# A change to a kernel

A Trainium2 kernel in raw Bass. Each change is traced through the code before it is run; then its result is given, and at the end why.

## The inputs

The reference program's inputs, by name, type and shape:

~~~text
x: float32 [1, 512, 512]
ctx_1024: float32 [1, 8192, 512]
itok_BxS_0_4095: int32 [1, 512]
itok_BxS2_1_4095: int32 [1, 8192]
L0_xattn_W_q: float32 [512, 512]
L0_xattn_b_q: float32 [512]
L0_xattn_W_kv: float32 [512, 1024]
L0_xattn_b_kv: float32 [1024]
L0_xattn_W_o: float32 [512, 512]
L0_xattn_b_o: float32 [512]
L0_attn_w_qkv: float32 [512, 1536]
L0_attn_w_o: float32 [512, 512]
L0_attn_log_scale: float32 [16]
L0_ffn_router_w: float32 [32, 512]
L0_ffn_router_bias: float32 [32]
L0_ffn_gate_w: float32 [32, 128, 512]
L0_ffn_up_w: float32 [32, 128, 512]
L0_ffn_down_w: float32 [32, 512, 128]
L0_ffn_sgate_w: float32 [512, 512]
L0_ffn_sup_w: float32 [512, 512]
L0_ffn_sdown_w: float32 [512, 512]
~~~

## The kernel

This version passes the check below. Parts that the changes do not touch are left out, as marked.

~~~python
import math
from contextlib import ExitStack
import concourse.bass as bass
from concourse import mybir
F32 = mybir.dt.float32
F32R = mybir.dt.float32r
I32 = mybir.dt.int32
ALU = mybir.AluOpType
ACT = mybir.ActivationFunctionType
AX = mybir.AxisListType.X
T = 512
D = 512
NKEY = 8192
NCH = 16
NE = 36
SCALE = 1.0 / math.sqrt(32.0)
EPS = 1e-5
MAGIC = 12582912.0
INV2PI = 0.15915494309189535
P2A = 6.28125
P2B = 0.0019350051879882812
P2C = 3.019915981956753e-07
HALF_PI = 1.5707963267948966
NEG = -1.0e30
class Engine:
    def __init__(self, e, sem):
        self.e, self.sem, self.n, self.seen = e, sem, 0, {}
    def wait(self, *marks):
        for m in marks:
            if m is None:
                continue
            if isinstance(m, list):
                self.wait(*m)
                continue
            sem, value = m
            if self.seen.get(id(sem), 0) < value:
                self.e.wait_ge(sem, value)
                self.seen[id(sem)] = value
    def sig(self, ins):
        self.n += 1
        ins.then_inc(self.sem, 1)
        return (self.sem, self.n)
    def last(self):
        return (self.sem, self.n) if self.n else None
class Lane:
    def __init__(self, sem):
        self.sem, self.n = sem, 0
    def dma(self, q, out, in_):
        out, in_ = (a.bitcast(F32) if a.dtype == F32R else a for a in (out, in_))
        q.e.dma_start(out, in_).then_inc(self.sem, 16)
        self.n += 16
        return (self.sem, self.n)
def build(nc, A, out):
    top = ExitStack()
    with top:
        def sem(name):
            return top.enter_context(nc.semaphore(name))
        PE = Engine(nc.tensor, sem("pe_done"))
        DV = Engine(nc.vector, sem("dve_done"))
        AC = Engine(nc.scalar, sem("act_done"))
        PL = Engine(nc.gpsimd, sem("pool_done"))
        SP = Engine(nc.sync, sem("sp_done"))
        lanes = []
        def lane(name):
            lanes.append(Lane(sem(name)))
            return lanes[-1]
        def stack():
            st = ExitStack()
            def sb(name, shape, dt=F32):
                return st.enter_context(nc.sbuf_tensor(name, shape, dt))
            return st, sb
        def barrier(but=()):
            marks = [x.last() for x in (PE, DV, AC, PL)] + [(l.sem, l.n) for l in lanes if l.n and l not in but]
            for x in (PE, DV, AC, PL, SP):
                x.wait(marks)
        def split(src, hi, lo, ready, free=None, lo_engine=None):
            AC.wait(ready, free)
            m = AC.sig(nc.scalar.copy(hi, src))
            x = lo_engine or DV
            x.wait(ready, free, m)
            return x.sig(x.e.tensor_tensor(lo, src, hi.bitcast(F32), ALU.subtract))
        def mm3(o, lh, ll, rh, rl, nk, first=True, last=True, between=None):
            for k in range(nk):
                for i, (a_, b_) in enumerate(((lh, rh), (lh, rl), (ll, rh))):
                    ins = nc.tensor.matmul(o, a_(k), b_(k), start=first and k + i == 0,
                                           stop=last and k == nk - 1 and i == 2)
                    if between and k + i < nk + 1:
                        between()
            return ins
        kscr = nc.dram_tensor("kscr", (4, NCH, 2, 128, 512), F32, kind="Internal").ap()
        vscr = nc.dram_tensor("vscr", (4, NCH, 128, 512), F32, kind="Internal").ap()
        cscr = nc.dram_tensor("cscr", (8, 2, 2, 16, 2, 512), F32, kind="Internal").ap()
        qscr = nc.dram_tensor("qscr", (4, 128, 4, 512), F32, kind="Internal").ap()
        wscr = nc.dram_tensor("wscr", (NE, 512), F32, kind="Internal").ap()
        PS = top.enter_context(nc.psum_tensor("PS", [128, 8, 512], F32))
        base, sbp = stack()
        ident = sbp("ident", [128, 128])
        cst = sbp("cst", [128, 48])
        ones = sbp("ones", [128, 32])
        X = sbp("X", [128, 4, 512])
        st6 = sbp("st6", [128, 4, 6])
        mv = sbp("mv", [128, 4, 2])
        rstd = sbp("rstd", [128, 4])
        epst = sbp("epst", [128, 1])
        hpi = sbp("hpi", [128, 1])
        l_c = lane("l_const")
        l_a = lane("l_a")
        l_b = lane("l_b")
        l_w = lane("l_w")
        t_const = l_c.dma(SP, ident[:, :], A["c_ident"])
        t_const = l_c.dma(SP, cst[:, :], A["cst"])
        t_x = l_a.dma(SP, X[:, :, :], A["x"].rearrange("o (t p) d -> p (o t) d", p=128))
        t_ones = DV.sig(nc.vector.memset(ones[:, :], 1.0))
        DV.sig(nc.vector.memset(hpi[:, :], HALF_PI))
        t_eps = DV.sig(nc.vector.memset(epst[:, :], EPS))
        def warm(n, bank):
            for i in range(n):
                nc.tensor.matmul(PS[:, bank, 0:128], ident[:, :], ident[:, :], start=True, stop=True)
        def normalize(src, xn, t, ready):
            DV.wait(ready)
            m = DV.sig(nc.vector.bn_stats(st6[:, t, :], src[:, t, :]))
            DV.wait(m)
            m = DV.sig(nc.vector.bn_aggr(mv[:, t, :], st6[:, t, :]))
            AC.wait(m, t_eps)
            m = AC.sig(nc.scalar.activation(rstd[:, t:t + 1], mv[:, t, 1:2], ACT.Sqrt, bias=epst[:, 0:1]))
            DV.wait(m)
            m = DV.sig(nc.vector.reciprocal(rstd[:, t:t + 1], rstd[:, t:t + 1]))
            DV.wait(m)
            return DV.sig(nc.vector.tensor_scalar(xn[:, t, :], src[:, t, :], mv[:, t, 0:1], rstd[:, t:t + 1],
                                                  ALU.subtract, ALU.mult))
        def transpose_tile(xn, hT, lT, t, ready):
            PE.wait(ready, t_const)
            for c in range(4):
                ins = nc.tensor.transpose(PS[:, 4 + t, c * 128:(c + 1) * 128], xn[:, t, c * 128:(c + 1) * 128], ident[:, :])
            cols = slice(t * 128, (t + 1) * 128)
            return split(PS[:, 4 + t, :].rearrange("p (c n) -> p c n", c=4), hT[:, :, cols], lT[:, :, cols], PE.sig(ins))
        def transpose_split(blk, hT, lT, ready, free=None):
            PE.wait(ready, t_const, free)
            tr = []
            for c in range(4):
                for t in range(4):
                    ins = nc.tensor.transpose(PS[:, c, t * 128:(t + 1) * 128], blk(t, c), ident[:, :])
                tr.append(PE.sig(ins))
            done = []
            for c in range(4):
                done.append(split(PS[:, c, :], hT[:, c, :], lT[:, c, :], tr[c], free))
            return done
        cross, sbc = stack()
        nm = sbc("nm", [128, 16, 4])
        R = [sbc(f"R{i}", [128, 4, 512], F32R) for i in range(4)]
        cs2 = sbc("cs2", [128, 2, 4, 512])
        two, sbt = stack()
        Wh = sbt("Wh", [128, 4, 1024], F32R)
        Wl = sbt("Wl", [128, 4, 1024], F32R)
        khd = [sbt(f"khd{i}", [128, 4, 768], F32R) for i in range(2)]
# ... lines 156 to 164 left out
        def write_parts(q, ln, parts, first=0):
            for i, p_ in enumerate(parts):
                m_ = ln.dma(q, qscr[first + i], p_[:, :, :])
            return m_
        def Qs(p_, ix, cols=slice(0, 512)):
            x_ = (Wh, Wl)[ix // 8]
            o_ = ix % 8 * 512
            return x_[p_, o_ // 1024, o_ % 1024 + cols.start:o_ % 1024 + cols.stop]
# ... lines 173 to 175 left out
        kr = [sbx(f"kr{i}", [128, 4, 512]) for i in range(2)]
# ... lines 177 to 182 left out
        wq, wk, wv, xn, qsw = y[0], vo[0], kr[1], ks, ks
# ... lines 184 to 196 left out
        m = AC.sig(nc.scalar.copy(wqh[:, :, :], wq[:, :, :]))
        PL.wait(t_wq, m)
        t_wqs = PL.sig(nc.gpsimd.tensor_tensor(wql[:, :, :], wq[:, :, :], wqh[:, :, :].bitcast(F32), ALU.subtract))
        PE.wait(t_const)
        warm(22, 7)
        t_n = [normalize(X, xn, t, t_x) for t in range(4)]
        t_q = [transpose_tile(xn, xh, xl, t, t_n[t]) for t in range(4)]
        t_wks = split(wk[:, :, :], Wh[:, :, 0:512], Wl[:, :, 0:512], t_wk)
        t_wvs = split(wv[:, :, :], Wh[:, :, 512:1024], Wl[:, :, 512:1024], t_wv, None, PL)
        DV.wait(tp, t_const)
        m = DV.sig(nc.vector.tensor_copy(ang[:, :], posi))
        DV.wait(m)
# ... lines 209 to 214 left out
        for part in (P2A, P2B, P2C):
# ... lines 216 to 219 left out
        t_ang = m
        l_t = lane("l_table")
        l_y = lane("l_y")
        SP.wait(t_wqs)
        t_y0 = l_y.dma(SP, y[0][:, :, :], A["y"][0].rearrange("p (k n) -> p k n", k=4))
        t_y0s = split(y[0][:, :, :], yh[0][:, :, :], yl[0][:, :, :], t_y0, None, PL)
        PE.wait(t_q, t_wqs)
# ... lines 227 to 233 left out
        def swap(q, ln, dst, src):
            for r in range(0, 128, 32):
                ln.dma(q, dst[r:r + 16, :, :], src[r + 16:r + 32, :, :])
                m_ = ln.dma(q, dst[r + 16:r + 32, :, :], src[r:r + 16, :, :])
            return m_
# ... lines 239 to 262 left out
        def query_parts():
            t_qs = split(qe[:, :, :], qh[:, :, :], ql[:, :, :], t_qrot)
            SP.wait(t_qs)
            return t_qs, write_parts(SP, l_q, (qh, ql))
# ... lines 267 to 276 left out
        slot, events = [0], {}
        def at_slot(n, fn, *a_):
            events.setdefault(n, []).append((fn, a_))
        def tick():
            for fn, a_ in events.pop(slot[0], []):
                fn(*a_)
            slot[0] += 1
        def load_y(c):
            if c < NCH:
                SP.wait(yhm.get(c - 1), ylm.get(c - 1))
                yin[c] = l_y.dma(SP, y[0][:, :, :], A["y"][c].rearrange("p (k n) -> p k n", k=4))
        def load_cs(c):
            if c < NCH:
                SP.wait(ropes_done.get(c - 2))
                for r in range(0, 128, 32):
                    csm[c] = l_cs[c % 2].dma(SP, cs[c % 2][r:r + 32, :, :],
                                             cscr[c // 2, c % 2].rearrange("s f t n -> (s f) t n"))
        def y_high(c, k):
            AC.wait(yin[c], k_use.get(c - 2))
            yhm[c] = AC.sig(nc.scalar.copy(yh[c % 2][:, k, :], y[0][:, k, :]))
        def y_low(c):
            PL.wait(yin[c], k_use.get(c - 2), yhm[c])
            ylm[c] = PL.sig(nc.gpsimd.tensor_tensor(yl[c % 2][:, :, :], y[0][:, :, :], yh[c % 2][:, :, :].bitcast(F32),
                                                    ALU.subtract))
            load_y(c + 1)
# ... lines 302 to 316 left out
        def key_high(c, g):
            x_ = khd[c % 2]
            AC.wait(ropes[c][g], max_last.get(c - 2), kh_out.get(c - 2))
            khm[c, g] = AC.sig(nc.scalar.copy(x_[:, g, 0:512], kr[c % 2][:, g, :]))
            DV.wait(ropes[c][g], max_last.get(c - 2))
            khd_m[c, g] = DV.sig(nc.vector.tensor_tensor(x_[:, g, 512:768], kr[c % 2][:, g, 0:256], kr[c % 2][:, g, 256:512],
                                                         ALU.subtract))
        def key_low(c):
            PL.wait(khm[c, 3], kl_out.get(c - 1))
            kl_m[c] = PL.sig(nc.gpsimd.tensor_tensor(kl[:, :, :], kr[c % 2][:, :, :], kh[c % 2][:, :, :].bitcast(F32),
                                                     ALU.subtract))
            SP.wait(khm[c, 3])
            kh_out[c] = l_ko.dma(SP, kscr[:, c, 0].rearrange("g p n -> p g n"), kh[c % 2][:, :, :])
            SP.wait(kl_m[c])
            kl_out[c] = l_ko.dma(SP, kscr[:, c, 1].rearrange("g p n -> p g n"), kl[:, :, :])
        def score_pairs(c, g, qp, which, left, right):
            for t in range(2):
                qt = 2 * qp + t
                for hd in range(4):
                    rows = slice(32 * hd, 32 * hd + 32)
                    keys = slice(256, 512) if hd // 2 == which else slice(512, 768)
                    o = PS[:, 2 * (left if hd // 2 == which else right) + hd % 2, t * 256:(t + 1) * 256]
                    ins = nc.tensor.matmul(o, qh[rows, g, qt * 128:(qt + 1) * 128], khd[c % 2][rows, g, keys],
                                           start=True, stop=True)
            return PE.sig(ins)
        def relu(i, b, m):
            AC.wait(m)
            return AC.sig(nc.scalar.activation(rel[i][:, :, :, :],
                                               PS[:, 2 * b:2 * b + 2, :].rearrange("p j (t n) -> p j t n", t=2), ACT.Relu))
        def larger(c, g, qp, hp, i, b, *marks):
            DV.wait(*marks)
            for j in range(2):
                for t in range(2):
                    m = DV.sig(nc.vector.tensor_tensor_reduce(
                        out=rel[i][:, j, t, :], in0=PS[:, 2 * b + j, t * 256:(t + 1) * 256], in1=rel[i][:, j, t, :],
                        scale=1.0, scalar=NEG, op0=ALU.add, op1=ALU.max,
                        accum_out=mpart[:, 4 * (2 * hp + j) + g, 2 * qp + t, c:c + 1]))
            return m
        def maxima_1(c, i):
            g, qp = i // 2, i % 2
            r = [(cycle[0] + j) % 3 for j in range(3)]
            PE.wait(t_qsplit, khm[c, g], khd_m[c, g], maxfree[r[0]], maxfree[r[1]])
            m = score_pairs(c, g, qp, 0, r[0], r[1])
            half[c, i] = r, relu(0, r[1], m)
        def maxima_2(c, i):
            g, qp = i // 2, i % 2
            r, t_r = half.pop((c, i))
            cycle[0] += 1
            PE.wait(maxfree[r[2]], t_r)
            max_last[c] = m = score_pairs(c, g, qp, 1, r[1], r[2])
            maxfree[r[2]] = t_l = relu(1, r[2], m)
            maxfree[r[1]] = larger(c, g, qp, 1, 0, r[1], m, t_r)
            maxfree[r[0]] = larger(c, g, qp, 0, 1, r[0], t_l)
# ... lines 370 to 375 left out
        NB = 4 * NCH
        kin, vin, qk_use, pv_use = {}, {}, {}, {}
        def load_k(n):
            if n >= NB:
                return
            g, c = n // NCH, n % NCH
            i = n % 3
            SP.wait(pv_use.get(n - 3), qk_use.get(n - 3))
            for row, part in ((0, 0), (32, 0), (64, 1)):
                kin[n] = l_k[i].dma(SP, kp[i][row:row + 32, :, :], kscr[g, c, part].rearrange("(h p) n -> p h n", h=4))
            vin[n] = l_v[i].dma(SP, vt[i], vscr[g, c].rearrange("p (j n) -> p j n", j=4))
        yin[1], yhm[0], ylm[0] = t_y1, t_y0s, t_y0s
        SP.wait(t_cscr)
        load_cs(0)
        load_cs(1)
        PE.wait(ev, t_wks, t_wvs)
        AC.wait(t_wks, t_wvs)
        def at(u, m, fn, *a_):
            at_slot(12 * u + m, fn, *a_)
        for c in range(NCH):
# ... lines 396 to 406 left out
        for c in range(NCH):
            kev[c] = []
            for u in range(8):
# ... lines 410 to 412 left out
                H, L = yh[c % 2], yl[c % 2]
# ... lines 414 to 425 left out
                if u < 4:
                    AC.wait(kl_m.get(c - 2))
                    m = AC.sig(nc.scalar.activation(kr[c % 2][:, u, :], PS[:, 6 + b, :], ACT.Identity,
                                                    bias=cst[:, 12 + u:13 + u]))
                    kev[c].append(m)
                else:
                    AC.wait(v_out.get(c - 1))
                    m = AC.sig(nc.scalar.copy(vo[0][:, :, (u - 4) * 128:(u - 3) * 128],
                                              PS[:, 6 + b, :].rearrange("p (g n) -> p g n", g=4)))
# ... lines 435 to 443 left out
        for i, w_ in enumerate((0, 1, 0)):
# ... lines 445 to 449 left out
        load_k(1)
        PL.wait(max_last[NCH - 2], kl_out[NCH - 1])
        for i in range(2):
            PL.sig(nc.gpsimd.memset(kp[i][96:97, :, :].bitcast(F32), 1.0))
# ... lines 454 to 460 left out
        P = [sb2(f"P{i}", [128, 4, 512]) for i in range(4)]
        acc = [[sb2(f"acc{g}{i}", [128, 4, 512]) for i in range(2)] for g in range(2)]
        rec = sb2("rec", [128, 512])
        on = [sb2(f"on{i}", [128, 512]) for i in range(2)]
# ... lines 465 to 467 left out
        ex = sb2("ex", [128, 4])
        for qt in range(4):
# ... lines 470 to 476 left out
        for j, x_ in enumerate((Wh, Wl)):
# ... lines 478 to 482 left out
        def pool(ins):
            m_ = PL.sig(ins)
            PL.wait(m_)
            return m_
# ... lines 487 to 498 left out
        Pfree, expm, accm = {}, {}, {}
        O, DEN = PS[:, 6, :], PS[:, 7, :]
        dfree = None
        total = NB * 4
        PE.wait(t_qst, t_qmx, t_k1, t_ones)
        accfree = [None, None]
        final = {}
        def on_pe(kt):
            return kt % 8 == 7
        def denominators(g):
            PE.wait(accm[64 * g + 62], accm[64 * g + 61])
            for i in range(2):
                for hd in range(4):
                    ins = nc.tensor.matmul(PS[32 * hd:32 * hd + 32, 7, :], ones[:, :], acc[g % 2][i][:, hd, :],
                                           start=False, stop=i == 1)
            accfree[g % 2] = final[g] = PE.sig(ins)
        def outputs(g):
            DV.wait(final[g])
            m_ = DV.sig(nc.vector.reciprocal(rec[:, :], DEN))
            DV.wait(m_, onm[g])
            free = m_
            o = on[g % 2]
            m_ = DV.sig(nc.vector.tensor_tensor(o[:, :], o[:, :], rec[:, :], ALU.mult))
            DV.wait(m_)
            m_ = DV.sig(nc.vector.tensor_scalar(o[:, :], o[:, :], cst[:, 16 + g:17 + g], None, ALU.add))
            DV.wait(m_)
            m_ = DV.sig(nc.vector.tensor_copy(R[0][:, g, :], o[:, :]))
            DV.wait(m_)
            return free, DV.sig(nc.vector.tensor_tensor(R[1][:, g, :], o[:, :], R[0][:, g, :].bitcast(F32), ALU.subtract))
        onm = {}
        def scores(p):
            s, pr = p // 2, p % 2
            n, j = s // 4, s % 4
            g = s // 64
            b = p % 3
            PE.wait(kin[n], spfree[b])
            for i in range(2):
                hd = 2 * pr + i
                ins = nc.tensor.matmul(PS[:, 2 * b + i, :], kp[n % 3][0:97, hd, j * 128:(j + 1) * 128],
                                       Qs(slice(0, 97), 4 * hd + g), start=True, stop=True)
            m = PE.sig(ins)
            if j == 3:
                qk_use[n] = m
            AC.wait(m, Pfree.get(s - 4), accm.get(s - 4))
            expm[s, pr] = spfree[b] = AC.sig(nc.scalar.activation(
                P[s % 4][:, 2 * pr:2 * pr + 2, :], PS[:, 2 * b:2 * b + 2, :], ACT.Exp, scale=SCALE))
        def add_up(s):
# ... lines 546 to 550 left out
            before = [q for q in range(s - 1, s - 5, -1) if q >= 0 and not on_pe(q)][1] if nth >= 2 else None
            DV.wait(expm[s, 0], expm[s, 1])
            if nth < 2:
                DV.wait(accfree[g % 2], t_wos if g == 1 else None)
                accm[s] = DV.sig(nc.vector.tensor_copy(a[:, :, :], P[s % 4][:, :, :]))
            else:
                DV.wait(accm[before])
                accm[s] = DV.sig(nc.vector.tensor_tensor(a[:, :, :], a[:, :, :], P[s % 4][:, :, :], ALU.add))
        def values(z):
            n, j = z // 4, z % 4
            g, kt = z // 64, z % 64
            PE.wait(vin[n], expm[z, 0], expm[z, 1])
            if kt == 0:
                PE.wait(onm.get(g - 1))
            for hd in range(4):
                ins = nc.tensor.matmul(PS[32 * hd:32 * hd + 32, 6, :], vt[n % 3][:, j, 32 * hd:32 * hd + 32],
                                       P[z % 4][:, hd, :], start=kt == 0, stop=kt == 63)
            if kt == 63:
                m = PE.sig(ins)
                AC.wait(m)
                onm[g] = AC.sig(nc.scalar.copy(on[g % 2][:, :], O))
            if on_pe(kt):
                if kt == 7:
                    PE.wait(dfree)
                for hd in range(4):
                    ins = nc.tensor.matmul(PS[32 * hd:32 * hd + 32, 7, :], ones[:, :], P[z % 4][:, hd, :],
                                           start=kt == 7, stop=False)
            Pfree[z] = pv_use[n] = PE.sig(ins)
            if j == 3:
                load_k(n + 3)
        load_k(2)
        queue, turn = [], 0
# ... lines 583 to 600 left out
        for z in queue:
            values(z)
        denominators(3)
        dfree, t_ot = outputs(3)
        PE.wait(expm[total - 1, 0], expm[total - 1, 1])
        warm(26, 0)
        barrier()
        s2.close()
        two.close()
        me, sbe = stack()
        W = [sbe(f"We{i}", [128, 1536]) for i in range(3)]
# ... lines 612 to 616 left out
        sq, sbq = stack()
        V2 = sbq("V2", [128, 4, 512])
        QK = [[sbq(f"QK{i}{w_}", [128, 4, 512], F32R) for w_ in "hl"] for i in range(2)]
        def project(extra, xn, hT, lT, between=None):
            if extra is not None:
                for qt in range(4):
                    m_ = DV.sig(nc.vector.tensor_tensor(X[:, qt, :], X[:, qt, :], extra, ALU.add))
                DV.wait(m_)
            norm, done = [], []
            for qt in range(6):
                if qt < 4:
                    PE_m = PE.sig(mm3(PS[:, qt, :], lambda k: R[0][:, k, qt * 128:(qt + 1) * 128],
                                      lambda k: R[1][:, k, qt * 128:(qt + 1) * 128],
                                      lambda k: R[2][:, k, :], lambda k: R[3][:, k, :], 4))
                    DV.wait(PE_m)
                    m_ = DV.sig(nc.vector.tensor_tensor(X[:, qt, :], X[:, qt, :], PS[:, qt, :], ALU.add))
                    norm.append(normalize(X, xn, qt, m_))
                if qt >= 4:
                    warm(6, 7)
                if qt >= 2:
                    done.append(transpose_tile(xn, hT, lT, qt - 2, norm[qt - 2]))
            return done, PE_m
        sz, sbw = stack()
        bo = W[0][:, 0:512]
        xn2 = sbw("xn2", [128, 4, 512])
        qk = [sbw(f"qk{i}", [128, 4, 512]) for i in range(2)]
        w3 = [qk[0], qk[1], V2]
        xsw = [xn2, sbw("xsw", [128, 4, 512])]
        idr = sbw("idr", [128, 128], F32R)
        onr = sbw("onr", [128, 128], F32R)
# ... lines 647 to 649 left out
        mxz = [sbw(f"mxz{i}", [128, 4, 128]) for i in range(2)]
        nmz = [sbw(f"nmz{i}", [128, 512], F32R) for i in range(2)]
        sw, sbv = stack()
        w3h = [sbv(f"w3h{i}", [128, 4, 512], F32R) for i in range(2)] + [R[2]]
        w3l = [sbv(f"w3l{i}", [128, 4, 512], F32R) for i in range(2)] + [R[3]]
        t = l_c.dma(SP, bo, A["b_o"].to_broadcast([128, 512]))
        DV.wait(t)
        t_mask = l_m.dma(SP, mask, A["c_mask"])
        l_w3 = [lane(f"l_w3{i}") for i in range(3)]
        t_w3 = [l_w3[p_].dma(SP, w3[p_][:, :, :], A["w_qkv"].rearrange("(k p) n -> p k n", p=128)[:, :, p_ * 512:(p_ + 1) * 512])
                for p_ in range(3)]
        AC.wait(t_ang2)
        m = AC.sig(nc.scalar.activation(cs2[:, 0, :, :], cs2[:, 1, :, :], ACT.Abs))
        AC.wait(m, t_eps)
        AC.sig(nc.scalar.activation(cs2[:, 1, :, :], cs2[:, 1, :, :], ACT.Sin))
        t_sin = AC.sig(nc.scalar.activation(cs2[:, 0, :, :], cs2[:, 0, :, :], ACT.Sin, scale=-1.0, bias=hpi[:, 0:1]))
        def split_w3(p_, free=None):
            return split(w3[p_][:, :, :], w3h[p_][:, :, :], w3l[p_][:, :, :], t_w3[p_], free, PL)
        t_ws = [split_w3(0)]
        t_xT, t_used = project(bo, xn2, R[0], R[1])
        t_ws += [split_w3(1), split_w3(2, t_used)]
        DV.wait(t_sin)
        t_cs2 = DV.sig(nc.vector.tensor_scalar(cs2[:, 1, :, :], cs2[:, 1, :, :], cst[:, 20:21], None, ALU.mult))
        for i in range(2):
            t_mxz = PL.sig(nc.gpsimd.memset(mxz[i][:, :, :], 0.0))
        AC.wait(t_const)
        AC.sig(nc.scalar.copy(idr[:, :], ident[:, :]))
        AC.sig(nc.scalar.activation(onr[:, :], ident[:, :], ACT.Identity, scale=0.0, bias=1.0))
# ... lines 678 to 681 left out
        def rotate(part, g):
            x, y_ = qk[part][:, g, :], xsw[part][:, g, :]
            DV.wait(evs[part][g], t_cs2, t_xT)
            a_ = DV.sig(nc.vector.stream_shuffle(y_, x, halves))
            DV.wait(a_)
            a_ = DV.sig(nc.vector.tensor_tensor(x, x, cs2[:, 0, g, :], ALU.mult))
            b_ = DV.sig(nc.vector.tensor_tensor(y_, y_, cs2[:, 1, g, :], ALU.mult))
            DV.wait(a_, b_)
            rot[part, g] = DV.sig(nc.vector.tensor_tensor(x, x, y_, ALU.add))
        def parts(part, g):
            AC.wait(rot[part, g])
            hi[part, g] = AC.sig(nc.scalar.copy(QK[part][0][:, g, :], qk[part][:, g, :]))
        def low_part(part, g):
            DV.wait(hi[part, g], rot[part, g])
            hl2[part, g] = DV.sig(nc.vector.tensor_tensor(QK[part][1][:, g, :], qk[part][:, g, :],
                                                          QK[part][0][:, g, :].bitcast(F32), ALU.subtract))
        rows = [slice(32 * hd, 32 * hd + 32) for hd in range(4)]
        mred, t_nmt, t_nmz, st_use = {}, {}, {}, {}
        pairfree = [None] * 4
        turn = [0]
        def row_maxima(g, qt, hp, b):
            w = 128 * (qt + 1)
            PE.wait(hi[0, g], hi[1, g], pairfree[b], t_mkr)
            for hd in (2 * hp, 2 * hp + 1):
                nc.tensor.matmul(PS[:, 2 * b + hd % 2, 0:w], QK[0][0][rows[hd], g, qt * 128:(qt + 1) * 128],
                                 QK[1][0][rows[hd], g, 0:w], start=True, stop=False)
            for hd in (2 * hp, 2 * hp + 1):
                ins = nc.tensor.matmul(PS[:, 2 * b + hd % 2, w - 128:w], idr[:, :], mkr[:, 0:128], start=False, stop=True)
            DV.wait(PE.sig(ins), t_nmt.get(g - 2), t_mxz)
            pairfree[b] = mred[g] = DV.sig(nc.vector.tensor_reduce(
                mxz[g % 2][:, qt, 64 * hp:64 * hp + 64:32], PS[:, 2 * b:2 * b + 2, 0:w], AX, ALU.max, negate=True))
        early = [(g, qt, hp) for g in range(2) for qt in (3, 2, 1, 0) for hp in range(2)]
        def between_values():
            if slots[0] >= 18 and slots[0] % 3 == 2 and early:
                row_maxima(*early.pop(0), turn[0] % 2)
                turn[0] += 1
            slots[0] += 1
        slots = [0]
        for part in range(3):
            PE.wait(t_ws[part], t_xT)
            evs[part] = []
            for u in range(4):
# ... lines 724 to 731 left out
                              lambda k: R[0][:, k, :], lambda k: R[1][:, k, :], 4)
                else:
                    ins = mm3(o, lambda k: R[0][:, k, u * 128:(u + 1) * 128], lambda k: R[1][:, k, u * 128:(u + 1) * 128],
                              lambda k: w3h[2][:, k, :], lambda k: w3l[2][:, k, :], 4, between=between_values)
                AC.wait(PE.sig(ins), t_ws[part])
                if part == 0:
                    ins = nc.scalar.mul(qk[0][:, u, :], o, SCALE)
# ... lines 739 to 743 left out
                    if u:
                        parts(part, u - 1)
                        low_part(part, u - 1)
                if part == 2:
                    between_values()
            if part < 2:
                parts(part, 3)
                low_part(part, 3)
        t_v = evs[2]
# ... lines 753 to 756 left out
        t_rw = l_r.dma(SP, rb[:, :], A["router_b"].to_broadcast([128, 32]))
        SP.wait(t_mkr, t_v)
        for e in range(3):
            l_e[e].dma(SP, W[e][:, :], A["w_e"][e])
# ... lines 761 to 763 left out
        rc = [sb4(f"rc{i}", [128, 512]) for i in range(2)]
        oc = [sb4(f"oc{i}", [128, 512]) for i in range(2)]
        pairfree[2], pairfree[3] = evs[2][1], evs[2][3]
        def shifts(g):
            b = 2
            PE.wait(mred[g], pairfree[b])
            for qt in range(4):
                ins = nc.tensor.transpose(PS[:, 2 * b, qt * 128:(qt + 1) * 128], mxz[g % 2][:, qt, :], ident[:, :])
            t_nmt[g] = PE.sig(ins)
            AC.wait(t_nmt[g], st_use.get(g - 2))
            pairfree[b] = t_nmz[g] = AC.sig(nc.scalar.copy(nmz[g % 2][:, :], PS[:, 2 * b, :]))
        pfree, ex2, bursts = {}, {}, []
        def scores(g, j):
            n = len(bursts)
            bursts.append((g, j))
            w = 512 - 128 * j
            bs = (0, 1)
            PE.wait(t_nmz[g], hl2[0, g], hl2[1, g], pairfree[0], pairfree[1])
            o = [PS[:, 2 * bs[hd // 2] + hd % 2, 0:w] for hd in range(4)]
            for i, (kp_, qp_) in enumerate(((0, 0), (1, 0), (0, 1))):
                for hd in range(4):
                    nc.tensor.matmul(o[hd], QK[1][kp_][rows[hd], g, j * 128:(j + 1) * 128],
                                     QK[0][qp_][rows[hd], g, 128 * j:512], start=i == 0, stop=False)
            for hd in range(4):
                nc.tensor.matmul(o[hd], onr[rows[hd], :], nmz[g % 2][rows[hd], 128 * j:512], start=False, stop=False)
            for hd in range(4):
                ins = nc.tensor.matmul(o[hd][:, 0:128], idr[:, :], mkr[:, 128:256], start=False, stop=True)
                if hd % 2:
                    st_use[g] = m = PE.sig(ins)
                    b = bs[hd // 2]
                    AC.wait(m, pfree.get(n - 3))
                    pairfree[b] = ex2[n] = AC.sig(nc.scalar.activation(
                        Pt[n % 3][:, hd - 1:hd + 1, 0:w], PS[:, 2 * b:2 * b + 2, 0:w], ACT.Exp))
        t_at, oc_free, t_wos = {}, {}, []
        def values(n):
            g, j = bursts[n]
            w = 512 - 128 * j
            PE.wait(ex2[n], oc_free.get(g - 1), pairfree[3])
            for hd in range(4):
                nc.tensor.matmul(PS[rows[hd], 6, 128 * j:512], V2[:, j, 128 * g + 32 * hd:128 * g + 32 * hd + 32],
                                 Pt[n % 3][:, hd, 0:w], start=j == 0, stop=j == 3)
            for hd in range(4):
                ins = nc.tensor.matmul(PS[rows[hd], 7, 128 * j:512], ones[:, :], Pt[n % 3][:, hd, 0:w],
                                       start=j == 0, stop=j == 3)
            pfree[n] = m = PE.sig(ins)
            if j == 3:
                AC.wait(m, t_at.get(g - 2))
                c_ = AC.sig(nc.scalar.copy(oc[g % 2][:, :], PS[:, 6, :]))
                DV.wait(m)
                r_ = DV.sig(nc.vector.reciprocal(rc[g % 2][:, :], PS[:, 7, :]))
                oc_free[g] = [c_, r_]
                DV.wait(c_, r_)
                m = DV.sig(nc.vector.tensor_tensor(oc[g % 2][:, :], oc[g % 2][:, :], rc[g % 2][:, :], ALU.mult))
                t_at[g] = split(oc[g % 2][:, :], R[0][:, g, :], R[1][:, g, :], m)
        for i, x_ in enumerate(early):
            row_maxima(*x_, i % 4 if i < len(early) - 4 else i % 3)
        shifts(0)
        late = {g: [(g + 2, qt, hp) for qt in (0, 1, 2, 3) for hp in range(2)] for g in range(2)}
        for g in range(4):
            for j in range(4):
                scores(g, j)
                n = len(bursts) - 1
                if j == 1 and g < 3:
                    shifts(g + 1)
                if g < 2:
                    row_maxima(*late[g][2 * j], 2)
                if n:
                    values(n - 1)
                if g < 2:
                    row_maxima(*late[g][2 * j + 1], 2)
                if g == 2:
                    t_wos.append(split(qk[0][:, j, :], R[2][:, j, :], R[3][:, j, :], t_wo, t_v, PL))
            if g == 2:
                t_rws = split(rw[:, :, :], rwh[:, :, :], rwl[:, :, :], t_rw)
        values(15)
        PE.wait(list(t_at.values()), t_wos)
        t_xT, _ = project(None, xn2, R[0], R[1])
        barrier(l_e)
        s4.close()
        sz.close()
# ... lines 844 to 862 left out
        def load_e(e):
            if e >= NE:
                return
            SP.wait(es.get(e - 3))
            win[e] = l_e[e % 3].dma(SP, W[e % 3][:, :], A["w_e"][e])
        def load_wb(e):
            if e >= NE:
                return
            SP.wait(hm.get(e - 3))
            wbin[e] = l_wb[e % 3].dma(SP, wb[e % 3][:, :], wscr[e:e + 1, :].to_broadcast([128, 512]))
        def split_e(e):
            if e < NE:
                es[e] = split(W[e % 3][:, :], Eh[e % 4][:, :], El[e % 4][:, :], win[e], dn.get(e - 4), PL)
        for e in range(3):
            win[e] = (l_e[e].sem, l_e[e].n)
        t_wT0 = PL.sig(nc.gpsimd.memset(wT[:, :], 1.0))
        PE.wait(t_rws, t_xT)
        m = PE.sig(mm3(PS[0:32, 0, :], lambda k: rwh[:, k, :], lambda k: rwl[:, k, :],
                       lambda k: xh3[:, k, :], lambda k: xl3[:, k, :], 4))
# ... lines 882 to 924 left out
        def weights_out():
            PE.wait(t_rp)
            for t in range(4):
                ins = nc.tensor.transpose(PS[0:32, 0, t * 128:(t + 1) * 128], rp[:, t, :], ident[:, :])
            m = PE.sig(ins)
            AC.wait(m, t_wT0)
            m = AC.sig(nc.scalar.copy(wT[0:32, :], PS[0:32, 0, :]))
            SP.wait(m)
            t_ws = l_c.dma(SP, wscr, wT[:, :])
            return t_ws
        PE.wait(t_xT)
        def weigh(e):
            x = hf_[e % 2][:, :]
            DV.wait(um[e], wbin[e])
            m_ = DV.sig(nc.vector.tensor_tensor(x, x, wb[e % 3][:, :], ALU.mult))
            hm[e] = split(x, hh[e % 2][:, :], hl_[e % 2][:, :], m_, dn.get(e - 2))
        for e in range(NE + 2):
            if e < NE:
                if e >= 1:
                    split_e(e + 1)
                H, L = Eh[e % 4], El[e % 4]
# ... lines 946 to 958 left out
                G, U = PS[:, 4 + 2 * (e % 2), :], PS[:, 5 + 2 * (e % 2), :]
# ... lines 960 to 967 left out
            if e >= 2:
                z = e - 2
                PE.wait(hm[z])
                H, L = Eh[z % 4][:, 1024:1536], El[z % 4][:, 1024:1536]
# ... lines 972 to 982 left out
        SP.wait([(l.sem, l.n) for l in lanes if l.n])
# ... lines 984 to 987 left out
INV_FREQ = None
def kernel(**inputs):
# ... lines 990 to 993 left out
    I = {k: np.asarray(v) for k, v in inputs.items()}
# ... lines 995 to 1007 left out
    cols = np.concatenate([perm, 512 + perm, 1024 + np.arange(512)])
# ... lines 1009 to 1016 left out
    cst = np.zeros((128, 48), f)
# ... lines 1018 to 1043 left out
    feed, A = {}, {}
    for name, a in ar.items():
        a = np.ascontiguousarray(a)
        feed["in_" + name] = a
        A[name] = nc.dram_tensor("in_" + name, a.shape, _mybir.dt.from_np(a.dtype), kind="ExternalInput").ap()
    out = nc.dram_tensor("out_0", (1, 512, 512), _mybir.dt.float32, kind="ExternalOutput").ap()
# ... lines 1050 to 1053 left out
~~~

## The check

Each version is built for the chip and then run in the instruction-level simulator with its race detector on. The run must end, and the outputs must be finite and agree with the reference within bounds. A version can fail by a data race, a semaphore race, a deadlock, NaN or inf, wrong values, a read of memory that it has not written, or a refusal by the build. The simulator fills memory that was never written with NaN and refuses most reads of bytes that still belong to an earlier tile.

## Change 1, to the kernel above

~~~diff
--- before.py
+++ after.py
@@ -103,6 +103,7 @@
         rstd = sbp("rstd", [128, 4])
         epst = sbp("epst", [128, 1])
         hpi = sbp("hpi", [128, 1])
+        zero = sbp("zero", [128, 1])
         l_c = lane("l_const")
         l_a = lane("l_a")
         l_b = lane("l_b")
@@ -111,6 +112,7 @@
         t_const = l_c.dma(SP, cst[:, :], A["cst"])
         t_x = l_a.dma(SP, X[:, :, :], A["x"].rearrange("o (t p) d -> p (o t) d", p=128))
         t_ones = DV.sig(nc.vector.memset(ones[:, :], 1.0))
+        DV.sig(nc.vector.memset(zero[:, :], 0.0))
         DV.sig(nc.vector.memset(hpi[:, :], HALF_PI))
         t_eps = DV.sig(nc.vector.memset(epst[:, :], EPS))
         def warm(n, bank):
@@ -149,6 +151,8 @@
         nm = sbc("nm", [128, 16, 4])
         R = [sbc(f"R{i}", [128, 4, 512], F32R) for i in range(4)]
         cs2 = sbc("cs2", [128, 2, 4, 512])
+        w3q = sbc("w3q", [128, 4, 512])
+        l_w3 = [lane(f"l_w3{i}") for i in range(3)]
         two, sbt = stack()
         Wh = sbt("Wh", [128, 4, 1024], F32R)
         Wl = sbt("Wl", [128, 4, 1024], F32R)
@@ -200,6 +204,8 @@
         PE.wait(t_const)
         warm(22, 7)
         t_n = [normalize(X, xn, t, t_x) for t in range(4)]
+        t_bo = l_c.dma(SP, kr[0][:, 0, :], A["b_o"].to_broadcast([128, 512]))
+        w_qkv = A["w_qkv"].rearrange("(k p) n -> p k n", p=128)
         t_q = [transpose_tile(xn, xh, xl, t, t_n[t]) for t in range(4)]
         t_wks = split(wk[:, :, :], Wh[:, :, 0:512], Wl[:, :, 0:512], t_wk)
         t_wvs = split(wv[:, :, :], Wh[:, :, 512:1024], Wl[:, :, 512:1024], t_wv, None, PL)
@@ -220,6 +226,9 @@
         t_ang = m
         l_t = lane("l_table")
         l_y = lane("l_y")
+        PL.wait(t_bo, t_n)
+        for t in range(4):
+            t_xb = PL.sig(nc.gpsimd.tensor_tensor(X[:, t, :], X[:, t, :], kr[0][:, 0, :], ALU.add))
         SP.wait(t_wqs)
         t_y0 = l_y.dma(SP, y[0][:, :, :], A["y"][0].rearrange("p (k n) -> p k n", k=4))
         t_y0s = split(y[0][:, :, :], yh[0][:, :, :], yl[0][:, :, :], t_y0, None, PL)
@@ -388,8 +397,9 @@
         SP.wait(t_cscr)
         load_cs(0)
         load_cs(1)
+        t_w3 = [l_w3[0].dma(SP, w3q[:, :, :], w_qkv[:, :, 0:512])]
         PE.wait(ev, t_wks, t_wvs)
-        AC.wait(t_wks, t_wvs)
+        AC.wait(t_wks, t_wvs, t_xb)
         def at(u, m, fn, *a_):
             at_slot(12 * u + m, fn, *a_)
         for c in range(NCH):
@@ -601,9 +611,64 @@
         for z in queue:
             values(z)
         denominators(3)
-        dfree, t_ot = outputs(3)
-        PE.wait(expm[total - 1, 0], expm[total - 1, 1])
-        warm(26, 0)
+        def out_product(qt, k, start, stop):
+            cols = slice(qt * 128, (qt + 1) * 128)
+            for i, (a_, w_) in enumerate(((R[0], R[2]), (R[0], R[3]), (R[1], R[2]))):
+                ins = nc.tensor.matmul(PS[:, qt, :], a_[:, k, cols], w_[:, k, :], start=start and i == 0, stop=stop and i == 2)
+            return ins
+        def out_first(ready, free):
+            PE.wait(free)
+            for k in range(3):
+                PE.wait(ready[k])
+                for qt in range(4):
+                    out_product(qt, k, k == 0, False)
+        def out_last(o, rc_, den, bias, ready):
+            pm = []
+            for qt in range(4):
+                cols = slice(qt * 128, (qt + 1) * 128)
+                DV.wait(ready)
+                m_ = DV.sig(nc.vector.reciprocal(rc_[:, cols], den[:, cols]))
+                DV.wait(m_)
+                m_ = DV.sig(nc.vector.tensor_tensor(o[:, cols], o[:, cols], rc_[:, cols], ALU.mult))
+                AC.wait(m_)
+                hi_ = AC.sig(nc.scalar.activation(R[0][:, 3, cols], o[:, cols], ACT.Identity, bias=bias))
+                DV.wait(m_, hi_)
+                m_ = DV.sig(nc.vector.scalar_tensor_tensor(R[1][:, 3, cols], o[:, cols], bias, R[0][:, 3, cols].bitcast(F32),
+                                                           ALU.add, ALU.subtract))
+                PE.wait(m_, hi_)
+                pm.append(PE.sig(out_product(qt, 3, False, True)))
+            return pm
+        def add_and_measure(pm):
+            for qt in range(4):
+                DV.wait(pm[qt])
+                m_ = DV.sig(nc.vector.tensor_tensor(X[:, qt, :], X[:, qt, :], PS[:, qt, :], ALU.add))
+                DV.wait(m_)
+                m_ = DV.sig(nc.vector.bn_stats(st6[:, qt, :], X[:, qt, :]))
+                DV.wait(m_)
+                m_ = DV.sig(nc.vector.bn_aggr(mv[:, qt, :], st6[:, qt, :]))
+            AC.wait(m_)
+            m_ = AC.sig(nc.scalar.activation(rstd[:, :], mv[:, :, 1], ACT.Sqrt, bias=epst[:, 0:1]))
+            DV.wait(m_)
+            return DV.sig(nc.vector.reciprocal(rstd[:, :], rstd[:, :]))
+        def normalized(xn, hT, lT, ready):
+            tr, done = [], []
+            for qt in range(4):
+                DV.wait(ready)
+                m_ = DV.sig(nc.vector.tensor_scalar(xn[:, qt, :], X[:, qt, :], mv[:, qt, 0:1], rstd[:, qt:qt + 1],
+                                                    ALU.subtract, ALU.mult))
+                PE.wait(m_, t_const)
+                for c in range(4):
+                    ins = nc.tensor.transpose(PS[:, 4 + qt, c * 128:(c + 1) * 128], xn[:, qt, c * 128:(c + 1) * 128], ident[:, :])
+                tr.append(PE.sig(ins))
+            for qt in range(4):
+                cols = slice(qt * 128, (qt + 1) * 128)
+                done.append(split(PS[:, 4 + qt, :].rearrange("p (c n) -> p c n", c=4), hT[:, :, cols], lT[:, :, cols], tr[qt]))
+            return done
+        out_first([t_wos, t_wos, t_ot], [expm[total - 1, 0], expm[total - 1, 1]])
+        AC.wait(onm[3])
+        AC.sig(nc.scalar.activation(ex[:, 0:1], epst[:, 0:1], ACT.Sqrt))
+        pm = out_last(on[1], rec, DEN, cst[:, 19:20], [final[3], onm[3]])
+        t_rstd = add_and_measure(pm)
         barrier()
         s2.close()
         two.close()
@@ -617,30 +682,10 @@
         sq, sbq = stack()
         V2 = sbq("V2", [128, 4, 512])
         QK = [[sbq(f"QK{i}{w_}", [128, 4, 512], F32R) for w_ in "hl"] for i in range(2)]
-        def project(extra, xn, hT, lT, between=None):
-            if extra is not None:
-                for qt in range(4):
-                    m_ = DV.sig(nc.vector.tensor_tensor(X[:, qt, :], X[:, qt, :], extra, ALU.add))
-                DV.wait(m_)
-            norm, done = [], []
-            for qt in range(6):
-                if qt < 4:
-                    PE_m = PE.sig(mm3(PS[:, qt, :], lambda k: R[0][:, k, qt * 128:(qt + 1) * 128],
-                                      lambda k: R[1][:, k, qt * 128:(qt + 1) * 128],
-                                      lambda k: R[2][:, k, :], lambda k: R[3][:, k, :], 4))
-                    DV.wait(PE_m)
-                    m_ = DV.sig(nc.vector.tensor_tensor(X[:, qt, :], X[:, qt, :], PS[:, qt, :], ALU.add))
-                    norm.append(normalize(X, xn, qt, m_))
-                if qt >= 4:
-                    warm(6, 7)
-                if qt >= 2:
-                    done.append(transpose_tile(xn, hT, lT, qt - 2, norm[qt - 2]))
-            return done, PE_m
         sz, sbw = stack()
-        bo = W[0][:, 0:512]
         xn2 = sbw("xn2", [128, 4, 512])
         qk = [sbw(f"qk{i}", [128, 4, 512]) for i in range(2)]
-        w3 = [qk[0], qk[1], V2]
+        w3 = [w3q, qk[1], V2]
         xsw = [xn2, sbw("xsw", [128, 4, 512])]
         idr = sbw("idr", [128, 128], F32R)
         onr = sbw("onr", [128, 128], F32R)
@@ -652,26 +697,28 @@
         sw, sbv = stack()
         w3h = [sbv(f"w3h{i}", [128, 4, 512], F32R) for i in range(2)] + [R[2]]
         w3l = [sbv(f"w3l{i}", [128, 4, 512], F32R) for i in range(2)] + [R[3]]
-        t = l_c.dma(SP, bo, A["b_o"].to_broadcast([128, 512]))
-        DV.wait(t)
         t_mask = l_m.dma(SP, mask, A["c_mask"])
-        l_w3 = [lane(f"l_w3{i}") for i in range(3)]
-        t_w3 = [l_w3[p_].dma(SP, w3[p_][:, :, :], A["w_qkv"].rearrange("(k p) n -> p k n", p=128)[:, :, p_ * 512:(p_ + 1) * 512])
-                for p_ in range(3)]
+        t_w3 += [l_w3[p_].dma(SP, w3[p_][:, :, :], w_qkv[:, :, p_ * 512:(p_ + 1) * 512]) for p_ in (1, 2)]
+        def w3_high(p_):
+            AC.wait(t_w3[p_])
+            return AC.sig(nc.scalar.copy(w3h[p_][:, :, :], w3[p_][:, :, :]))
+        def w3_low(p_, m_):
+            DV.wait(t_w3[p_], m_)
+            return DV.sig(nc.vector.tensor_tensor(w3l[p_][:, :, :], w3[p_][:, :, :], w3h[p_][:, :, :].bitcast(F32), ALU.subtract))
+        for i in range(2):
+            t_mxz = PL.sig(nc.gpsimd.memset(mxz[i][:, :, :], 0.0))
+        w3m = [w3_high(0)]
+        t_xT = normalized(xn2, R[0], R[1], t_rstd)
+        t_ws = [w3_low(0, w3m[0])]
         AC.wait(t_ang2)
         m = AC.sig(nc.scalar.activation(cs2[:, 0, :, :], cs2[:, 1, :, :], ACT.Abs))
         AC.wait(m, t_eps)
         AC.sig(nc.scalar.activation(cs2[:, 1, :, :], cs2[:, 1, :, :], ACT.Sin))
         t_sin = AC.sig(nc.scalar.activation(cs2[:, 0, :, :], cs2[:, 0, :, :], ACT.Sin, scale=-1.0, bias=hpi[:, 0:1]))
-        def split_w3(p_, free=None):
-            return split(w3[p_][:, :, :], w3h[p_][:, :, :], w3l[p_][:, :, :], t_w3[p_], free, PL)
-        t_ws = [split_w3(0)]
-        t_xT, t_used = project(bo, xn2, R[0], R[1])
-        t_ws += [split_w3(1), split_w3(2, t_used)]
+        w3m += [w3_high(1), w3_high(2)]
         DV.wait(t_sin)
         t_cs2 = DV.sig(nc.vector.tensor_scalar(cs2[:, 1, :, :], cs2[:, 1, :, :], cst[:, 20:21], None, ALU.mult))
-        for i in range(2):
-            t_mxz = PL.sig(nc.gpsimd.memset(mxz[i][:, :, :], 0.0))
+        t_ws += [w3_low(1, w3m[1]), w3_low(2, w3m[2])]
         AC.wait(t_const)
         AC.sig(nc.scalar.copy(idr[:, :], ident[:, :]))
         AC.sig(nc.scalar.activation(onr[:, :], ident[:, :], ACT.Identity, scale=0.0, bias=1.0))
@@ -698,7 +745,6 @@
         rows = [slice(32 * hd, 32 * hd + 32) for hd in range(4)]
         mred, t_nmt, t_nmz, st_use = {}, {}, {}, {}
         pairfree = [None] * 4
-        turn = [0]
         def row_maxima(g, qt, hp, b):
             w = 128 * (qt + 1)
             PE.wait(hi[0, g], hi[1, g], pairfree[b], t_mkr)
@@ -710,13 +756,6 @@
             DV.wait(PE.sig(ins), t_nmt.get(g - 2), t_mxz)
             pairfree[b] = mred[g] = DV.sig(nc.vector.tensor_reduce(
                 mxz[g % 2][:, qt, 64 * hp:64 * hp + 64:32], PS[:, 2 * b:2 * b + 2, 0:w], AX, ALU.max, negate=True))
-        early = [(g, qt, hp) for g in range(2) for qt in (3, 2, 1, 0) for hp in range(2)]
-        def between_values():
-            if slots[0] >= 18 and slots[0] % 3 == 2 and early:
-                row_maxima(*early.pop(0), turn[0] % 2)
-                turn[0] += 1
-            slots[0] += 1
-        slots = [0]
         for part in range(3):
             PE.wait(t_ws[part], t_xT)
             evs[part] = []
@@ -732,7 +771,7 @@
                               lambda k: R[0][:, k, :], lambda k: R[1][:, k, :], 4)
                 else:
                     ins = mm3(o, lambda k: R[0][:, k, u * 128:(u + 1) * 128], lambda k: R[1][:, k, u * 128:(u + 1) * 128],
-                              lambda k: w3h[2][:, k, :], lambda k: w3l[2][:, k, :], 4, between=between_values)
+                              lambda k: w3h[2][:, k, :], lambda k: w3l[2][:, k, :], 4)
                 AC.wait(PE.sig(ins), t_ws[part])
                 if part == 0:
                     ins = nc.scalar.mul(qk[0][:, u, :], o, SCALE)
@@ -744,8 +783,6 @@
                     if u:
                         parts(part, u - 1)
                         low_part(part, u - 1)
-                if part == 2:
-                    between_values()
             if part < 2:
                 parts(part, 3)
                 low_part(part, 3)
@@ -764,6 +801,8 @@
         rc = [sb4(f"rc{i}", [128, 512]) for i in range(2)]
         oc = [sb4(f"oc{i}", [128, 512]) for i in range(2)]
         pairfree[2], pairfree[3] = evs[2][1], evs[2][3]
+        AC.wait(t_v)
+        AC.sig(nc.scalar.activation(rstd[:, 0:1], epst[:, 0:1], ACT.Exp))
         def shifts(g):
             b = 2
             PE.wait(mred[g], pairfree[b])
@@ -794,7 +833,7 @@
                     AC.wait(m, pfree.get(n - 3))
                     pairfree[b] = ex2[n] = AC.sig(nc.scalar.activation(
                         Pt[n % 3][:, hd - 1:hd + 1, 0:w], PS[:, 2 * b:2 * b + 2, 0:w], ACT.Exp))
-        t_at, oc_free, t_wos = {}, {}, []
+        t_at, oc_free, t_wos, last_o = {}, {}, [], []
         def values(n):
             g, j = bursts[n]
             w = 512 - 128 * j
@@ -806,7 +845,11 @@
                 ins = nc.tensor.matmul(PS[rows[hd], 7, 128 * j:512], ones[:, :], Pt[n % 3][:, hd, 0:w],
                                        start=j == 0, stop=j == 3)
             pfree[n] = m = PE.sig(ins)
-            if j == 3:
+            if j == 3 and g == 3:
+                AC.wait(m, t_at.get(g - 2))
+                c_ = AC.sig(nc.scalar.copy(oc[1][:, :], PS[:, 6, :]))
+                last_o.extend([m, c_])
+            elif j == 3:
                 AC.wait(m, t_at.get(g - 2))
                 c_ = AC.sig(nc.scalar.copy(oc[g % 2][:, :], PS[:, 6, :]))
                 DV.wait(m)
@@ -815,29 +858,34 @@
                 DV.wait(c_, r_)
                 m = DV.sig(nc.vector.tensor_tensor(oc[g % 2][:, :], oc[g % 2][:, :], rc[g % 2][:, :], ALU.mult))
                 t_at[g] = split(oc[g % 2][:, :], R[0][:, g, :], R[1][:, g, :], m)
-        for i, x_ in enumerate(early):
-            row_maxima(*x_, i % 4 if i < len(early) - 4 else i % 3)
+        for i, (qt, hp) in enumerate((qt, hp) for qt in (3, 2, 1, 0) for hp in range(2)):
+            row_maxima(0, qt, hp, i % 3)
+            warm(4, 7)
         shifts(0)
-        late = {g: [(g + 2, qt, hp) for qt in (0, 1, 2, 3) for hp in range(2)] for g in range(2)}
+        rest = {g: [(g + 1, qt, hp) for qt in (3, 2, 1, 0) for hp in range(2)] for g in range(3)}
         for g in range(4):
             for j in range(4):
                 scores(g, j)
                 n = len(bursts) - 1
-                if j == 1 and g < 3:
-                    shifts(g + 1)
-                if g < 2:
-                    row_maxima(*late[g][2 * j], 2)
+                if g < 3:
+                    row_maxima(*rest[g][2 * j], 2)
                 if n:
                     values(n - 1)
-                if g < 2:
-                    row_maxima(*late[g][2 * j + 1], 2)
-                if g == 2:
+                if g < 3:
+                    row_maxima(*rest[g][2 * j + 1], 2)
+                    if j == 3:
+                        shifts(g + 1)
+                if g == 1:
                     t_wos.append(split(qk[0][:, j, :], R[2][:, j, :], R[3][:, j, :], t_wo, t_v, PL))
             if g == 2:
                 t_rws = split(rw[:, :, :], rwh[:, :, :], rwl[:, :, :], t_rw)
         values(15)
-        PE.wait(list(t_at.values()), t_wos)
-        t_xT, _ = project(None, xn2, R[0], R[1])
+        AC.sig(nc.scalar.activation(rstd[:, 0:1], epst[:, 0:1], ACT.Sqrt))
+        out_first([[t_wos, t_at[0]], t_at[1], t_at[2]], [pairfree[0], pairfree[1]])
+        pm = out_last(oc[1], rc[1], PS[:, 7, :], zero[:, 0:1], last_o)
+        t_rstd = add_and_measure(pm)
+        warm(8, 6)
+        t_xT = normalized(xn2, R[0], R[1], t_rstd)
         barrier(l_e)
         s4.close()
         sz.close()
~~~

### Trace

1. The hunks, in order.
- `zero` [128,1] in base, plus a DV memset.
- `w3q` [128,4,512], 8 KiB per partition, in `cross`; the `l_w3` lanes are created early.
- `t_bo`: an SP DMA on lane `l_c` into `kr[0][:, 0, :]`.
- PL adds b_o into X four times (`t_xb`); AC later waits `t_xb`; `w3q` is loaded early on `l_w3[0]`.
- End of the cross phase: `outputs(3)` and `warm(26, 0)` are replaced by `out_first`, `out_last` and `add_and_measure` (PS banks 0-3, 7; R, X, st6, mv, rstd).
- `project` and `bo` are removed; `w3[0]` becomes `w3q`; the w3 lows move from PL to DV; `normalized` uses banks 4-7.
- `between_values`, `early` and `turn=[0]` are removed. Eight `row_maxima(0, ...)` on pairs 0, 1, 2 now follow the part loop, each followed by `warm(4, 7)`.
- `rest` replaces `late`; the `t_wos` splits move to g == 1; a dummy Exp and a dummy Sqrt write `rstd`; the last projection uses the new helpers, with `warm(8, 6)`.

2. `zero` and `hpi`: is `zero` written before AC reads it as a bias? Its memset is signalled on DV before `t_eps`, and `normalize` has `AC.wait(m, t_eps)`. The DV semaphore is cumulative, so the write is covered.

3. `t_bo` on `l_c`: the two constant DMAs bring the lane to 32, and this one to 48. Can a `t_const` wait for 32 be met by parts of the third DMA? The Trainium skill's DMA page warns that two DMAs in flight on one semaphore can fill each other's counts. No printed line before `t_bo` makes SP wait for `t_const`; lines 184 to 196 are left out. This stays open as a possible semaphore hazard. The printed `l_ko` lane has the same form (`kh_out` and `kl_out` waited at intermediate values), so it is not certain that the check reports it.

4. X += b_o: `PL.wait(t_bo, t_n)` puts the adds after all four normalizations read X. Can AC overwrite `kr[0]` first? Chunk 0, u = 0 writes `kr[0]` on AC, and `AC.wait(t_wks, t_wvs, t_xb)` comes first. Other early uses of `kr[0]` would be in left-out lines. The X adds reach DV's later add through AC, then PE, then `pm`.

5. Space: `w3q` adds 8192 bytes per partition for three phases. Lines 164 to 196, 454 to 467 and 612 to 616 hold allocations or aliases that are not printed, so the total cannot be formed.

6. `out_first`, cross phase: it writes banks 0-3. The last score pairs are p = 510 (b = 0, banks 0, 1) and p = 511 (b = 1, banks 2, 3). `PE.wait(expm[255,0], expm[255,1])` covers both reads. For k = 0 the ready mark is `t_wos`; are R[0][:,0] and R[1][:,0] written? `outputs(0)` precedes group 3's additions on DV, and `denominators(3)` waits `accm[254]`, so the DV count includes it. k = 2 waits `t_ot`, whose last assignment is in left-out lines.

7. `out_last(on[1], rec, DEN, cst[:,19:20], ...)`: 3 % 2 = 1 and 16 + 3 = 19 agree with `outputs(3)`. Each slice goes reciprocal, wait, multiply, AC Identity with bias, `DV.wait(m_, hi_)`, subtract, `PE.wait(m_, hi_)`, three matmuls. DV reads bank 7 while PE writes banks 0-3, which are different banks. The result is o·rec + bias split into high and low, as before. All operands of `scalar_tensor_tensor` are in SBUF.

8. `add_and_measure`: bn_stats waits for the X add, bn_aggr waits for bn_stats. AC waits the last `m_`, which covers all four mv rows by count. `rstd[:, :]` and `mv[:, :, 1]` are both [128,4]. `barrier()` then orders everything before `s2.close()`.

9. `normalized` after the barrier: xn2 → transposes in banks 4-7 → AC copy → DV subtract. `tr[qt]` orders each bank's read after its write. R[0] and R[1] were last read before the barrier. `w3_high(2)` writes R[2], also read only before the barrier. `w3_low` waits `t_w3[p_], m_`. Part 1 overwrites `qk[1]` only after `t_ws[1]`, and part 2 overwrites V2 only after `t_ws[2]`. DV issues `w3_low(0)` before the sine wait, and AC needs nothing from DV there, so no cycle forms.

10. Part loop: the matmuls lose their `between` calls. The bank of `o` is in left-out lines 724 to 731. Printed lines place part 2, however: `pairfree[2], pairfree[3] = evs[2][1], evs[2][3]`. Pair b is banks 2b and 2b+1, so u = 0, 1 use banks 4, 5 and u = 2, 3 use banks 6, 7. The evacuation is on AC: `AC.wait(PE.sig(ins), t_ws[part])`. Hence `evs[2][3]` marks when AC has finished reading the last tile, bank 7 by this pairing.

11. The new early loop, first trip: i = 0 calls `row_maxima(0, 3, 0, 0)` and then `warm(4, 7)`. What has PE waited for by then? `PE.wait(hi[0, g], hi[1, g], pairfree[b], t_mkr)` with g = 0 and b = 0. `hi[0,0]` and `hi[1,0]` are AC marks of parts 0 and 1, earlier than every part 2 evacuation. `pairfree[0]` is None in the printed lines. `t_mkr` is assigned in left-out lines, but `row_maxima` used it during part 2 in the passing version, so it cannot depend on part 2's end. None of these is `evs[2][3]`.

12. `warm(4, 7)` is `nc.tensor.matmul(PS[:, bank, 0:128], ident..., start=True, stop=True)` and contains no wait. It overwrites columns 0:128 of bank 7 on all four quadrants. PE order places it after the u = 3 matmuls, but AC's copy of u = 3 starts only when those complete and runs beside PE. Do the four `row_maxima` matmuls in between order it? They only pass time. The added `AC.wait(t_v)` holds AC, not PE.

13. Do later trips wait? i = 1 uses pair 1, whose `pairfree` is None in the printed lines; i = 2 waits `evs[2][1]`, covering banks 4, 5 only. i = 3 waits `mred` from pair 0, a DV mark that does not depend on `evs[2][3]`. The wait on `pairfree[3]` stands in `values`, well after. The Trainium skill's PSUM page states that a TensorE write and a ScalarE read of one bank and quadrant together raise a collision. PE writes there with nothing between it and AC's read. Could a barrier stand in the left-out lines 753 to 763? With one, the printed `pairfree` marks and the `PE.wait(..., pairfree[3])` in `values` would be pointless, so it is unlikely.

14. The removed `project` also had `warm(6, 7)`, before `transpose_tile` for t = 2, 3. Its first call came before bank 7's t = 3 transpose, its second just before it, so it never met a reader of bank 7.

15. Remaining places. `rest` covers g = 1, 2, 3, eight items each; indices 2j and 2j+1 reach 7. All use pair 2, and `shifts(g + 1)` follows all eight and waits `mred` and `pairfree[2]`. mxz reuse waits `t_nmt.get(g - 2)`. The `t_wos` splits at g == 1 write R[2] with `t_v` as the free mark, which implies part 2's matmuls ended. The second `out_first` waits `pairfree[0]` and `pairfree[1]`, and `t_at[0..2]` exist. `last_o` is filled by `values(15)` before `out_last`. `warm(8, 6)` follows `PE.wait(m_, hi_)`, which depends on `last_o` and therefore on AC's copy of bank 6.

16. Weighing: the first fault expected is the unordered PE write of bank 7 by `warm(4, 7)` against AC's evacuation of the last value tile. The missing ordering exists on every schedule. The `l_c` count and the space sum are possible but unproven. Forecast: a data race on PSUM bank 7. The doubt lies in the unprinted bank expression and lines 753 to 763.

Verdict before the run: it fails with a data race (chance of passing: 13 in 100).

### Result

The version failed with a semaphore race.

~~~text
SemaphoreRace: SP (I-133) increments semaphore 105:l_const from 32 to 48 and is not ordered after PE (I-74)'s wait for it >= 32, which can be met by SP (I-49) (incremented it to 16), SP (I-50) (incremented it to 32) and also by SP (I-50) (incremented it to 32) and this update: on hardware the wait may pass after either.
~~~

## Trying a fix

Step 3 found this fault: `t_bo` is SP I-133, raising semaphore 105, `l_const`, from 32 to 48, and it is not ordered after PE I-74's wait for the 32 that SP I-49 and I-50 supply. The b_o load needs a lane of its own, which also frees DV's later `t_const` wait.

~~~diff
--- before.py
+++ after.py
@@ -205,5 +205,5 @@
         warm(22, 7)
         t_n = [normalize(X, xn, t, t_x) for t in range(4)]
-        t_bo = l_c.dma(SP, kr[0][:, 0, :], A["b_o"].to_broadcast([128, 512]))
+        t_bo = lane("l_bo").dma(SP, kr[0][:, 0, :], A["b_o"].to_broadcast([128, 512]))
         w_qkv = A["w_qkv"].rearrange("(k p) n -> p k n", p=128)
         t_q = [transpose_tile(xn, xh, xl, t, t_n[t]) for t in range(4)]
~~~

With its own lane the b_o load can no longer meet or disturb a wait on `l_const`, and `barrier()` still covers it because `lane` adds it to `lanes`. It costs one semaphore and no SBUF. The unordered write of bank 7 by `warm(4, 7)`, found in steps 11 to 13, is untouched and was hidden by the earlier stop, so a data race there is the likelier outcome. Chance of passing: 22 in 100.

The patched version failed with a data race.

~~~text
PsumBankConflict: PSUM bank conflict (core 0): Activation READ(PS) and the earlier PE WRITE(PS) both use PSUM bank 7, partitions 0-31, and nothing orders them: the earlier instruction is PE instruction #6124 and engine Activation is only synchronized with PE instructions through #6108. Two engines may not access one 2048-byte PSUM bank within the same 32-partition quadrant at the same time, reads included and whether or not their bytes overlap (here partitions 0-127 on PE and 0-127 on Activation): the bank is one single-ported RAM per partition and the hardware does not arbitrate. On trn2 the NEFF runs to completion and NRT reports TRAINIUM_NC_ERROR_TYPE_PSUM_COLLISION (NRT_EXEC_COMPLETED_WITH_ERR, code 1004), a colliding read can return corrupted data and a colliding Activation or DVE write is mostly dropped; measured for every pairing of a PE write, an Activation read or write and a DVE read or write in one block, clean across quadrants and across banks. Order the two with a semaphore wait, or put them on different banks. (neuron-cc's scheduler fences such pairs, in a pass concours
~~~

### A second try, on top of the first

The first fault is gone, and another that it hid now shows. Activation reads bank 7 knowing PE only through #6108, while PE #6124 has written it. From #6108, one trip of the new loop is four `row_maxima` matmuls and four from `warm(4, 7)`, so #6124 fits the end of trip two; trip three waits for `evs[2][1]`. #6108 is then likely the last matmul of part 2, u = 3, whose tile Activation copies out. Steps 11 to 13 found this. The line `warm(4, 7)` set it off. PE must wait for `pairfree[3]`, that is `evs[2][3]`, before the first warming matmul. After `row_maxima` is the latest such place and leaves that call unheld. `warm(8, 6)` already follows the copy of bank 6.

~~~diff
--- before.py
+++ after.py
@@ -861,4 +861,5 @@
         for i, (qt, hp) in enumerate((qt, hp) for qt in (3, 2, 1, 0) for hp in range(2)):
             row_maxima(0, qt, hp, i % 3)
+            PE.wait(pairfree[3])
             warm(4, 7)
         shifts(0)
~~~

`pairfree[3]` holds the mark of the copy out of bank 7, and this loop reassigns only pairs 0 to 2, so every warming write comes after that read. The copy needs only part 2's matmuls, already issued, so no cycle forms. Later trips find the mark already seen. No space or semaphore is added. The doubt is a further fault behind this one, in the new attention order or the last projection, which the trace found sound. Chance of passing: 77 in 100.

The patched version passed the check.

The run confirms both patches together in the simulator; the patched version was not run on a chip. The separate lane, and the wait that orders `warm(4, 7)` after the last value copy, cure both faults. The wait gives up the overlap of the warming matmuls with that copy; just before the loop would also do. Placing #6108 rests partly on left-out lines.

## Why change 1 failed

An increment that a wait did not count is safe when it is ordered after that wait, or after the increments that the wait counted. The first message shows that the b_o load had neither order. The Trainium skill's DMA page gives the physical cause: early engine completions of a later DMA can fill an earlier one's count, so on a chip PE could read `ident` before it has landed. Before the change, the next printed use of `l_c` followed `barrier()`.

For PSUM, two engines must not use one bank and quadrant unless a wait orders them; queue order on PE orders nothing on Activation. Before the change, no printed warming matmul stood between the value copies and `PE.wait(..., pairfree[3])` in `values`.

The trace in hindsight. Step 3 reached the cause, then left it open. Its doubt about lines 184 to 196 had a ground: they could not order SP after PE's later wait, but an SP wait for `t_const` there would have made the third load safe. The run shows that no such order exists. The `l_ko` comparison was no ground: nobody traced what orders that lane's updates against its waits, and a pass for one lane does not settle another.

Step 16 called the `l_c` count "possible but unproven" and ranked the bank 7 race above it, though `t_bo` comes far earlier in the program.

The race of steps 11 to 13 was a real second fault, hidden by the first: the first try's run reported a bank 7 conflict between PE and Activation.

To carry over. When a change adds a DMA to a semaphore that already has waits at a lower count, check that the issuing queue is ordered after each such wait or after the increments that it counts; if it is ordered after neither, a semaphore race is likely, since the new DMA's increments can fill the older count.
